# A change to a kernel

A Trainium2 kernel in raw Bass. Each change is traced through the code before it is run; then its result is given, and at the end why.

## The inputs

From the reference program:

~~~python
kernel_name = 'mk_vit_tower_d1_tok_img1024_r4_d50052'
~~~

The reference program's inputs, by name, type and shape:

~~~text
x: float32 [16, 256, 256, 1]
L0_tok_Wa: float32 [1024, 1]
L0_tok_ba: float32 [1]
L0_tok_Wd1: float32 [3072, 3]
L0_tok_bd1: float32 [3]
L0_tok_Wd2: float32 [12288, 3]
L0_tok_bd2: float32 [3]
L0_tok_Wd3: float32 [49152, 3]
L0_tok_bd3: float32 [3]
L0_attn_Wq: float32 [256, 256]
L0_attn_bq: float32 [256]
L0_attn_Wk: float32 [256, 256]
L0_attn_bk: float32 [256]
L0_attn_Wv: float32 [256, 256]
L0_attn_bv: float32 [256]
L0_ffn_w1: float32 [1024, 256]
L0_ffn_b1: float32 [1024]
L0_ffn_w2: float32 [256, 1024]
L0_ffn_b2: float32 [256]
~~~

## The kernel

This version passes the check below. Parts that the changes do not touch are left out, as marked.

~~~python
from contextlib import ExitStack
import concourse.bass as bass
from concourse import mybir
ALU = mybir.AluOpType
ACT = mybir.ActivationFunctionType
AX_X = mybir.AxisListType.X
F32 = mybir.dt.float32
# ... lines 8 to 13 stand in the diff
TOK = 256
E = 256
HEADS = 16
HD = E // HEADS
W = 64
HID = 4 * E
EPS = 1e-5
BIG = 3.0e38
PARTS = ((0, 0), (0, 1), (1, 0), (1, 1), (0, 2), (2, 0))
KROWS = HD * len(PARTS)
# ... lines 24 to 41 stand in the diff
        self.par = c % 2
        self.static = isinstance(r, int)
    def count(self, per, add=0):
        k = per * self.c + add
        return k if self.static else self.r * (2 * per) + k
    def half(self, per, add=0):
        k = per * (self.c // 2) + add
        return k if self.static else self.r * per + k
    def past(self, n):
        return not self.static or self.c >= n
    def back(self, n):
        return Image(self.r, self.c - n)
class Slot:
    def __init__(self, r, s):
        self.r, self.s = r, s
        self.static = isinstance(r, int)
    def image(self, off):
        c, rest = divmod(self.s - off, 8)
        if rest or (self.static and not 0 <= c < IMAGES):
            return None
        return Image(self.r, c)
    def stage(self, name):
        return self.image(OFF[name])
    def heads(self, name):
        for j in range(8):
            i = self.image(OFF[name] + j)
            if i is not None:
                yield i, j
    def pair(self, name):
        k, rest = divmod(self.s - TOFF[name], 16)
        if rest or (self.static and not 0 <= k < PAIRS):
            return None
        return Pair(self.r, k)
class Pair:
    def __init__(self, r, k):
        self.r, self.k = r, k
        self.static = isinstance(r, int)
    def count(self, per, add=0):
        k = per * self.k + add
        return k if self.static else self.r * per + k
    def index(self):
        return self.k if self.static else self.r + self.k
    def past(self, n):
        return not self.static or self.k >= n
# ... lines 86 to 93 left out
def build(nc, x, wqkv, w1, w2, wtok, small, rows, consts, out):
    h_dram = nc.dram_tensor("h_dram", [IMAGES, TOK, E], F32, kind="Internal").ap()
    qk_dram = nc.dram_tensor("qk_dram", [2, 2, 3, E, TOK], BF16, kind="Internal").ap()
    with ExitStack() as ctx:
        def sb(name, shape, dt=F32):
            return ctx.enter_context(nc.sbuf_tensor(name, shape, dt))
        def ps(name, shape):
            return ctx.enter_context(nc.psum_tensor(name, shape, F32))
        def sem(name):
# ... lines 103 to 108 stand in the diff
        small_sb = sb("small_sb", [P, 16])
        rows_sb = sb("rows_sb", [P, 2 * E + 10])
# ... lines 111 to 117 stand in the diff
        logit_scale = consts_sb[:, 2 * P:2 * P + 10]
        gate_scale = consts_sb[:, 2 * P + 10:2 * P + 20]
        bq, bk, b1 = small_sb[:, 0:2], small_sb[:, 2:4], small_sb[:, 4:12]
        phantoms, floor = small_sb[:, 12:14], small_sb[:, 14:16]
        bv, b2, logit_bias = rows_sb[:, 0:E], rows_sb[:, E:2 * E], rows_sb[:, 2 * E:2 * E + 10]
# ... lines 123 to 141 left out
        h1 = sb("h1", [P, 2, 2, E])
        stats = sb("stats", [P, 2, 6])
        mean_var = sb("mean_var", [P, 2, 2])
# ... lines 145 to 151 stand in the diff
        vals = sb("vals", [P, 2, HEADS, 4 * VW])
        maxes = sb("maxes", [P, 2, 2, HEADS])
# ... lines 154 to 161 left out
        res = sb("res", [P, 2, 2, E])
        h2 = sb("h2", [P, 2, 2, E])
        stats2 = sb("stats2", [P, 2, 6])
        mean_var2 = sb("mean_var2", [P, 2, 2])
# ... lines 166 to 172 stand in the diff
        ps_a = ps("ps_a", [P, 2, 512])
# ... lines 174 to 183 stand in the diff
        res_in = [sem(f"res_in{k}") for k in range(2)]
        qk_put = [sem(f"qk_put{k}") for k in range(2)]
        qk_got = [[sem(f"qk_got{g}{k}") for k in range(2)] for g in range(2)]
# ... lines 187 to 205 stand in the diff
                turn, k = divmod(at - back, len(order))
                s8, name = order[k]
                when = slot.s - slot.s % 8 + 8 * turn + s8
                if slot.static and not 0 <= (when - OFF[name]) // 8 < IMAGES:
                    continue
                sem_name, per, add = emptied[name]
                pe.wait_ge(S[sem_name], Slot(slot.r, when).stage(name).count(per, add + 1))
                return
# ... lines 214 to 217 left out
        with nc.Block() as block:
            @block.sync
            def _(sp):
                def load_tokens(dst, image, semaphore):
                    src = h_dram[image.c if image.static else image.r * 2 + image.c]
                    sp.dma_start(dst[:, 0, :], src[0:P, :]).then_inc(semaphore, 16)
                    sp.dma_start(dst[0:W, 1, :], src[3 * W:4 * W, :]).then_inc(semaphore, 16)
# ... lines 225 to 233 stand in the diff
                def body(slot):
                    if (p := slot.pair("x_load")) is not None:
                        if p.past(1):
                            sp.wait_ge(S["cols_split"], p.count(1))
                        sp.dma_start(xb[:], x[p.index()].rearrange("p (a b) -> p a b", a=8)).then_inc(x_in, 16)
                        if p.static and p.k == 0:
                            weights()
                    if (p := slot.pair("h_store")) is not None:
                        sp.wait_ge(S["merged"], p.count(1, 1))
                        for i in range(2):
                            for s in range(2):
                                rows_of = h_dram[p.index() * 2 + i, :, s * P:(s + 1) * P]
                                at = i * W + s * 32
# ... lines 247 to 257 left out
                    for g in range(2):
                        if (i := slot.stage(f"get{g}")) is not None:
                            wait_all(sp, (qk_put[i.par], i.half(32, 32)),
                                     *([(S["sb_done"], i.count(HEADS, -2 * HEADS + 8 * (g + 1)))] if i.past(2) else []))
                            for n, pair_ in enumerate(PARTS):
                                for t in range(2):
                                    src = qk_dram[i.par, t, pair_[t], g * P:(g + 1) * P, :]
# ... lines 265 to 275 left out
                    if (i := slot.stage("store")) is not None:
                        sp.wait_ge(S["final_ready"], i.count(1, 1))
                        dst = out[i.c if i.static else i.r * 2 + i.c]
                        sp.dma_start(dst, final[:]).then_inc(stored, 16)
                run_slots(sp, body)
                sp.wait_ge(h_stored, 64 * PAIRS)
                for k in range(2):
                    sp.wait_ge(qk_put[k], 32 * PAIRS)
                sp.wait_ge(stored, 16 * IMAGES)
            @block.gpsimd
# ... lines 286 to 291 stand in the diff
                    TT(apx, lo[:, 0::2, :], lo[:, 1::2, :], ALU.add)
                    TT(dets[0], lo[:, 0::2, :], lo[:, 1::2, :], ALU.subtract)
                    TT(dets[1], hi[:, 0::2, :], hi[:, 1::2, :], ALU.add)
# ... lines 295 to 305 left out
                def merge_cols(lo, hi, dst):
                    TT = nc.gpsimd.tensor_tensor
                    TT(dst[:, :, 0::2], lo, hi, ALU.add)
# ... lines 309 to 329 stand in the diff
                            nc.gpsimd.tensor_tensor(parts[t][:, 2], rest[t][:], parts[t][:, 1],
                                                    ALU.subtract).then_inc(S[f"{name}_low"], 1)
                    if (i := slot.stage("res")) is not None:
                        pool.wait_ge(S["att_half"], i.count(2, 2))
                        pool.wait_ge(res_in[i.par], i.half(48, 48))
                        if i.past(2):
                            pool.wait_ge(S["final_ready"], i.count(1, -1))
                        nc.gpsimd.tensor_tensor(h2[:, i.par], att[:], res[:, i.par], ALU.add).then_inc(S["h2_ready"], 1)
# ... lines 338 to 370 left out
                    if (p := slot.pair("merge_rows")) is not None:
                        merge_rows(apx1[:], det1, low, high)
                        pool.drain()
                    if (p := slot.pair("merge_cols")) is not None:
                        if p.past(1):
                            pool.wait_ge(h_stored, p.count(64))
                        merge_cols(low[:], high[:], merged)
                        pool.drain().then_inc(S["merged"], 1)
# ... lines 379 to 385 stand in the diff
                                act.wait_ge(S["up_done"], i.count(4, n + 1))
                                if n == 0 and i.past(1):
# ... lines 388 to 391 left out
                    for i, j in slot.heads("sb"):
                        for h in (2 * j, 2 * j + 1):
# ... lines 394 to 396 left out
                            if i.past(1) or h >= 4:
                                act.wait_ge(S["pv_done"], i.count(HEADS, h - 3))
# ... lines 399 to 404 stand in the diff
                            if i.past(1):
                                act.wait_ge(row_in[g][1 - i.par], i.back(1).half(16, 16))
                            nc.scalar.activation(neg_max_row[:, g, :], row_ps[g], ACT.Copy).then_inc(S["row_ready"], 1)
                    if (i := slot.stage("tr2")) is not None:
# ... lines 409 to 435 stand in the diff
                            nc.scalar.activation(parts[t][:, 1], rest[t][:], ACT.Copy).then_inc(S[f"{name}_mid"], 1)
                    if (i := slot.stage("mt1")) is not None:
                        act.wait_ge(S["neg_max_ready"], i.count(2, 2))
                        nc.scalar.activation(ghost[:, i.par], ghost_in[:, i.par], ACT.Exp).then_inc(S["ghost_ready"], 1)
                    if (i := slot.stage("v")) is not None:
                        act.wait_ge(S["vals_in"], i.count(1, 1))
                        v = vals[:, i.par]
# ... lines 443 to 476 stand in the diff
                            dve.wait_ge(S["sa_done"], i.count(HEADS, h + 1))
# ... lines 478 to 483 stand in the diff
                                if p.static and p.k == 0:
                                    dve.wait_ge(tok_w_in, 16)
# ... lines 486 to 512 left out
                    if (p := slot.pair("gates")) is not None:
# ... lines 514 to 523 left out
                        dve.drain()
                        V.tensor_tensor(gate[:], gate[:], gate_scale, ALU.mult)
                        dve.drain()
                    if (p := slot.pair("scale")) is not None:
                        for l, dets in enumerate((det1, det2, det3)):
                            for b in range(3):
# ... lines 530 to 550 stand in the diff
                            dve.wait_ge(S["max_done"], i.count(HEADS, 8 * g + 8))
                            if g == 0 and i.past(2):
# ... lines 553 to 556 left out
                            dve.drain()
                            V.tensor_scalar(ghost_in[:, i.par, :, hs], neg_max[:, i.par, :, hs], 0.0, None,
                                            ALU.min).then_inc(S["neg_max_ready"], 1)
                    for g in range(2):
                        if (i := slot.stage(f"ae{g}")) is not None:
# ... lines 562 to 572 left out
                            for b in range(2):
                                last = V.tensor_tensor(att[:, b, g * P:(g + 1) * P].rearrange("p (h d) -> p h d", d=HD),
# ... lines 575 to 577 left out
                    if (i := slot.stage("ln2_stats")) is not None:
# ... lines 579 to 581 left out
                        dve.drain()
                        V.bn_aggr(mean_var2[:, 0], stats2[:, 0])
                        V.bn_aggr(mean_var2[:, 1], stats2[:, 1]).then_inc(S["stats2_ready"], 1)
# ... lines 585 to 636 stand in the diff
                    mm(dst[:, 0:128], q[:, 0:128], k[:, 0:128], start=True, stop=True)
                    mm(dst[W:P, 128:192], q[:, 64:128], k[:, 128:192], start=True, stop=True)
                    mm(dst[:, 192:320], q[:, 128:256], k[:, 128:256], start=True, stop=True)
                    mm(dst[W:P, 320:384], q[:, 192:256], k[:, 64:128], start=True, stop=True).then_inc(S["sa_done"], 1)
                def scores_by_key(i, h):
                    q, k, dst = stack[0][:, i.par, h, :], stack[1][:, i.par, h, :], ps_b[:, h % 2, :]
# ... lines 643 to 645 left out
                    mm(dst[W:P, 256:320], k[:, 64:128], q[:, 192:256], start=True, stop=True).then_inc(S["sb_done"], 1)
                def attend(i, h):
                    pr, v = probs[:, h % 4, :], vals[:, i.par, h, :]
                    dst = ps_o[:, h // 8, (h % 8) * 2 * VW:(h % 8 + 1) * 2 * VW]
                    mm(dst[:, 0:VW], pr[:, 0:128], v[:, 0:VW], start=(h % 8 == 0), stop=False, skip_group_check=True)
                    mm(dst[:, VW:2 * VW], pr[:, 128:256], v[:, VW:2 * VW], start=False, stop=False, skip_group_check=True)
# ... lines 652 to 657 stand in the diff
                            if h % 8 == 0:
                                pe.wait_ge(row_in[h // 8][i.par], i.half(16, 16))
                            if i.past(1) or h >= 2:
                                pe.wait_ge(S["exp_done"], i.count(HEADS, h - 1))
                            if not i.past(2) and h == 0:
                                pe.wait_ge(S["vals_set"], 1)
# ... lines 664 to 678 left out
                            attend(i, h)
                    def wait_down():
# ... lines 681 to 725 stand in the diff
                            pe.wait_ge(S["neg_max_ready"], i.count(2, n + 1))
                            wait_bank(pe, slot, name)
                            for b in range(2):
                                last = nc.tensor.transpose(row_ps[n][:, b * P:(b + 1) * P],
# ... lines 730 to 746 stand in the diff
                                for f in range(HID // P):
                                    last = mm(g[:, b * E:(b + 1) * E], hid_q[:, f, b * P:(b + 1) * P], w2_q[:, f, :],
                                              start=(f == 0), stop=(f == HID // P - 1))
                            last.then_inc(S["down_done"], 1)
                    if len(names) < 2:
# ... lines 752 to 760 stand in the diff
           L0_attn_Wq, L0_attn_bq, L0_attn_Wk, L0_attn_bk, L0_attn_Wv, L0_attn_bv,
           L0_ffn_w1, L0_ffn_b1, L0_ffn_w2, L0_ffn_b2):
# ... lines 763 to 788 left out
    rows = np.concatenate([on_all(v) for v in (L0_attn_bv, L0_ffn_b2, L0_tok_bd3, L0_tok_bd2, L0_tok_bd1, L0_tok_ba)], axis=1)
    level = np.array([1, 1, 1, 2, 2, 2, 3, 3, 3, 3], np.float32)
    image_of = np.arange(P) // 64
    consts = np.concatenate([np.eye(P, dtype=np.float32), (image_of[:, None] == image_of[None]).astype(np.float32),
                             np.broadcast_to(0.5 ** level, (P, 10)).astype(np.float32),
                             np.broadcast_to(0.25 ** level, (P, 10)).astype(np.float32)], axis=1)
# ... lines 795 to 804 left out
~~~

## The check

Each version is built for the chip and then run in the instruction-level simulator with its race detector on. The run must end, and the outputs must be finite and agree with the reference within bounds. A version can fail by a data race, a semaphore race, a deadlock, NaN or inf, wrong values, a read of memory that it has not written, or a refusal by the build. The simulator fills memory that was never written with NaN and refuses most reads of bytes that still belong to an earlier tile. The race detector takes semaphore waits and drains, with what follows from them, as order. Queue order serves between TensorE's matmuls and transposes, except in the row-tile case below; on another engine it does not order a compute instruction's write after an earlier compute instruction's read, whatever the distance. It also counts as data races, when nothing orders them, two engines on one PSUM bank and 32-partition quadrant, reads included; two matmuls from different row tiles of one tiling mode into one bank and quadrant; and two Pool instructions in which different Q7 cores both read or both write the same 16 partitions, the cores being counted from each operand's start partition. A wait on an engine's compute instruction covers its earlier compute instructions. Most reads of SBUF or PSUM bytes last written under another tensor's name are refused, padding included.

## Change 1, to the kernel above

~~~diff
--- before.py
+++ after.py
@@ -8,6 +8,7 @@
 BF16 = mybir.dt.bfloat16
 FP16 = mybir.dt.float16
 FP8 = mybir.dt.float8e4
+I32 = mybir.dt.int32
 P = 128
 IMAGES = 16
 PAIRS = IMAGES // 2
@@ -24,18 +25,24 @@
 VW = HD + 1
 XC = 8 * 128
 D1, D2, D3, DA = 0, 768, 960, 1008
-OFF = dict(load_h=-7, ln1_stats=-5, ln1_rstd=-4, ln1_norm=-2, tr1=0, qt=1, q_mid=2, q_low=3, kt=2, k_mid=4, k_low=5,
-           put_q=4, put_k=6, get0=8, get1=12, sa=12, v=15, max0=16, mt0=17, max1=20, mt1=21, load_res=22, sb=20, pv=21,
-           ae0=25, ae1=29, res=30, ln2_stats=31, ln2_rstd=32, ln2_norm=33, tr2=34, up0=35, up1=36, up2=37, up3=38,
-           down=40, out_add=41, store=42)
-TOFF = dict(x_load=-28, wave_cols=-25, wave_rows=-24, wave_deep=-23, dot0=-22, dot1=-21, dot2=-20, dots_deep=-19,
+OFF = dict(load_h=-8, ln1_stats=-5, ln1_rstd=-4, ln1_norm=-3, n1_hi=-2, n1_lo=-1, tr1=0, qt=1, q_rest=2, q_mid=3,
+           q_low=4, put_q=5, kt=3, k_rest=4, k_mid=5, k_low=6, put_k=7, get0=9, get1=13, sa=12, v=12, max0=16, mt0=17,
+           max1=20, mt1=21, load_res=22, sb=20, pv=21, ae0=25, ae1=29, res=30, ln2_stats=31, ln2_rstd=32, ln2_norm=33,
+           n2_hi=34, n2_lo=35, tr2=36, up0=37, up1=38, up2=39, up3=40, down=42, out_add=43, store=44)
+TOFF = dict(x_load=-28, wave_cols=-25, wave_rows=-24, wave_deep=-23, dot0=-21, dot1=-20, dot2=-19, dots_deep=-18,
             dots_deeper=-18, sums=-17, logits=-16, expo=-15, gates=-14, scale=-13, merge_deep=-12, merge_rows=-11,
             merge_cols=-10, h_store=-9)
 FIRST_SLOT = min(TOFF.values())
 FIRST_ROUND, LAST_ROUND = 3, 6
 LAST_SLOT = 8 * (IMAGES - 1) + max(OFF.values())
-GENERAL = ((0, "tr1", 0), (0, "down", 1), (1, "qt", 0), (1, "mt0", 1), (2, "tr2", 1), (2, "kt", 0), (3, "up0", 1),
-           (4, "up1", 0), (5, "up2", 1), (5, "mt1", 0), (6, "up3", 0), (7, "v", 1))
+W_MAX, W_SCALE, W_SPLIT = -12, -11, -10
+GENERAL = ((0, "up3", 1), (0, "tr1", 0), (1, "qt", 1), (1, "mt0", 0), (2, "down", 0), (3, "kt", 1), (4, "v", 0),
+           (4, "tr2", 1), (5, "up0", 0), (5, "mt1", 1), (6, "up1", 1), (7, "up2", 0))
+BANK = {name: bank for _, name, bank in GENERAL}
+HI_LO = ((0, 0), (0, 1), (1, 0))
+N_SCALE = 2.0 ** 11
+W_TOP = 2.0 ** 14
+W_LEAST = 2.0 ** -100
 class Image:
     def __init__(self, r, c):
         self.r, self.c = r, c
@@ -103,6 +110,13 @@
             return ctx.enter_context(nc.semaphore(name))
         wqkv_sb = sb("wqkv_sb", [P, 3, 2, E])
         w1_sb = sb("w1_sb", [P, 2, HID])
+        wqkv_16 = sb("wqkv_16", [P, 2, 3, 2, E], FP16)
+        w1_16 = sb("w1_16", [P, 2, 2, HID], FP16)
+        w_abs = sb("w_abs", [P, 2, 4])
+        w_top = sb("w_top", [4, 4])
+        w_diag = sb("w_diag", [4, 8])
+        w_scale = sb("w_scale", [P, 8])
+        ones4 = sb("ones4", [4, P])
         w2_raw = sb("w2_raw", [P, HID // P, E])
         w2_q = sb("w2_q", [P, HID // P, E], FP8)
         wtok_sb = sb("wtok_sb", [P, 3 * DA + 16])
@@ -111,7 +125,9 @@
         consts_sb = sb("consts_sb", [P, 2 * P + 20])
         b2_q = sb("b2_q", [P, E], FP16)
         ident_bf = sb("ident_bf", [P, P], BF16)
+        ident_16 = sb("ident_16", [P, P], FP16)
         minus_half = sb("minus_half", [P, 2])
+        n_scale = sb("n_scale", [P, 2])
         eps = sb("eps", [P, 2])
         ident = consts_sb[:, 0:P]
         same_image = consts_sb[:, P:2 * P]
@@ -145,7 +161,8 @@
         var_eps = sb("var_eps", [P, 2])
         rstd = sb("rstd", [P, 2])
         n1 = sb("n1", [P, 2, E])
-        n1t = sb("n1t", [P, 2, 2, 6 * W])
+        n1_16 = sb("n1_16", [P, 2, 2, E], FP16)
+        n1t = sb("n1t", [P, 2, 2, 2, 6 * W], FP16)
         parts = [sb(f"parts_{t}", [P, 3, 2, TOK], BF16) for t in "qk"]
         rest = [sb(f"rest_{t}", [P, 2, TOK]) for t in "qk"]
         stack = [sb(f"stack_{t}", [KROWS + 1, 2, HEADS, TOK], BF16) for t in "qk"]
@@ -166,7 +183,8 @@
         var_eps2 = sb("var_eps2", [P, 2])
         rstd2 = sb("rstd2", [P, 2])
         n2 = sb("n2", [P, 2, E])
-        n2t = sb("n2t", [P, 2, TOK])
+        n2_16 = sb("n2_16", [P, 2, 2, E], FP16)
+        n2t = sb("n2t", [P, 2, 2, TOK], FP16)
         hid_q = sb("hid_q", [P, HID // P, TOK], FP8)
         mlp_q = sb("mlp_q", [P, 2, E], FP16)
         final = sb("final", [P, 2, E])
@@ -174,10 +192,11 @@
         ps_b = ps("ps_b", [P, 2, 512])
         ps_o = ps("ps_o", [P, 2, 512])
         ps_g = ps("ps_g", [P, 2, 512])
-        row_ps = [ps_g[:, 1 - g, 0:P].bitcast(BF16)[0:8, :] for g in range(2)]
-        sums_ps = ps_g[:, 0, 0:10]
+        row_ps = [ps_g[:, BANK[f"mt{g}"], 0:P].bitcast(BF16)[0:8, :] for g in range(2)]
+        sums_ps = ps_g[:, BANK["up3"], 0:10]
         w_in = sem("w_in")
         tok_w_in = sem("tok_w_in")
+        const_in = sem("const_in")
         x_in = sem("x_in")
         h_stored = sem("h_stored")
         h1_in = [sem(f"h1_in{k}") for k in range(2)]
@@ -187,19 +206,19 @@
         row_in = [[sem(f"row_in{g}{k}") for k in range(2)] for g in range(2)]
         stored = sem("stored")
         S = {n: sem(n) for n in (
-            "setup_dve", "vals_set",
+            "setup_dve", "vals_set", "w_abs_in", "w_abs_done", "w_diag_in", "w_scale_done", "w_scale_in", "w_hi", "w_lo",
             "cols_split", "waved", "dotted", "sums_done", "logits_in", "logits_ok", "expo_done", "scaled", "merged",
             "stats1", "rstd1_ready", "n1_ready", "tr1_done", "n1t_ready", "qt_done", "kt_done",
-            "q_high", "k_high", "q_rest", "k_rest", "q_mid", "k_mid", "q_low", "k_low",
+            "q_full", "k_full", "n1_hi", "n1_lo", "n2_hi", "n2_lo", "scale1", "scale2", "q_rest", "k_rest", "q_mid", "k_mid", "q_low", "k_low",
             "v_done", "vals_in", "vals_ready", "sa_done", "max_done", "neg_max_ready", "mt_done", "row_ready", "ghost_ready",
             "sb_done", "exp_done", "pv_done", "att_half", "h2_ready", "stats2_ready", "rstd2_ready", "n2_ready",
             "tr2_done", "n2t_ready", "up_done", "relu_done", "down_done", "mlp_ready", "final_ready", "pool_step", "eps1", "eps2")}
-        emptied = {"tr1": ("n1t_ready", 1, 0), "qt": ("q_rest", 1, 0), "kt": ("k_rest", 1, 0), "v": ("vals_in", 1, 0),
+        emptied = {"tr1": ("n1t_ready", 1, 0), "qt": ("q_full", 1, 0), "kt": ("k_full", 1, 0), "v": ("vals_in", 1, 0),
                    "mt0": ("row_ready", 2, 0), "mt1": ("row_ready", 2, 1), "tr2": ("n2t_ready", 1, 0),
                    "up0": ("relu_done", 4, 0), "up1": ("relu_done", 4, 1), "up2": ("relu_done", 4, 2),
                    "up3": ("relu_done", 4, 3), "down": ("mlp_ready", 1, 0)}
         def wait_bank(pe, slot, stage):
-            bank = dict((n, b) for _, n, b in GENERAL)[stage]
+            bank = BANK[stage]
             order = [(s, n) for s, n, b in GENERAL if b == bank]
             at = [n for _, n in order].index(stage)
             for back in range(1, 60):
@@ -225,9 +244,9 @@
                     sp.dma_start(dst[W:P, 1, :], src[2 * W:3 * W, :]).then_inc(semaphore, 16)
                 def weights():
                     sp.dma_start(wtok_sb[:], wtok).then_inc(tok_w_in, 16)
-                    sp.dma_start(consts_sb[:], consts).then_inc(w_in, 16)
+                    sp.dma_start(consts_sb[:], consts).then_inc(const_in, 16)
                     sp.dma_start(small_sb[:], small).then_inc(w_in, 16)
-                    sp.dma_start(rows_sb[:], rows).then_inc(w_in, 16)
+                    sp.dma_start(rows_sb[:], rows).then_inc(const_in, 16)
                     sp.dma_start(wqkv_sb[:], wqkv).then_inc(w_in, 16)
                     sp.dma_start(w1_sb[:], w1).then_inc(w_in, 16)
                     sp.dma_start(w2_raw[:], w2).then_inc(w_in, 16)
@@ -286,6 +305,7 @@
             def _(pool):
                 nc.gpsimd.memset(minus_half[:], -0.5)
                 nc.gpsimd.memset(eps[:], EPS)
+                nc.gpsimd.memset(n_scale[:], N_SCALE)
                 pool.drain()
                 def split_rows(lo, hi, dets, apx):
                     TT = nc.gpsimd.tensor_tensor
@@ -309,21 +329,27 @@
                     return TT(dst[:, :, 1::2], lo, hi, ALU.subtract)
                 lo2, hi2 = low[:, 0:4, 0:32], high[:, 0:4, 0:32]
                 lo3, hi3 = low[:, 0:2, 0:16], high[:, 0:2, 0:16]
-                def inverse_std(mv, ve, rs, chain, i, done):
+                def inverse_std(mv, ve, rs, chain, chain2, i, done):
                     nc.gpsimd.tensor_tensor(ve[:], mv[:, :, 1], eps[:], ALU.add).then_inc(chain, 1)
                     pool.wait_ge(chain, i.count(1, 1))
-                    nc.gpsimd.tensor_tensor(rs[:], ve[:], minus_half[:], ALU.pow).then_inc(done, 1)
+                    nc.gpsimd.tensor_tensor(ve[:], ve[:], minus_half[:], ALU.pow).then_inc(chain2, 1)
+                    pool.wait_ge(chain2, i.count(1, 1))
+                    nc.gpsimd.tensor_tensor(rs[:], ve[:], n_scale[:], ALU.mult).then_inc(done, 1)
                 def body(slot):
                     if (i := slot.stage("ln1_rstd")) is not None:
                         pool.wait_ge(S["stats1"], i.count(1, 1))
                         if i.past(1):
                             pool.wait_ge(S["n1_ready"], i.count(1))
-                        inverse_std(mean_var, var_eps, rstd, S["eps1"], i, S["rstd1_ready"])
+                        inverse_std(mean_var, var_eps, rstd, S["eps1"], S["scale1"], i, S["rstd1_ready"])
                     if (i := slot.stage("ln2_rstd")) is not None:
                         pool.wait_ge(S["stats2_ready"], i.count(1, 1))
                         if i.past(1):
                             pool.wait_ge(S["n2_ready"], i.count(1))
-                        inverse_std(mean_var2, var_eps2, rstd2, S["eps2"], i, S["rstd2_ready"])
+                        inverse_std(mean_var2, var_eps2, rstd2, S["eps2"], S["scale2"], i, S["rstd2_ready"])
+                    for n, src, dst in ((1, n1, n1_16), (2, n2, n2_16)):
+                        if (i := slot.stage(f"n{n}_lo")) is not None:
+                            pool.wait_ge(S[f"n{n}_hi"], i.count(1, 1))
+                            nc.gpsimd.tensor_tensor(dst[:, 1], src[:], dst[:, 0], ALU.subtract).then_inc(S[f"n{n}_lo"], 1)
                     for t, name in enumerate("qk"):
                         if (i := slot.stage(f"{name}_low")) is not None:
                             pool.wait_ge(S[f"{name}_mid"], i.count(1, 1))
@@ -379,7 +405,14 @@
                 run_slots(pool, body)
             @block.scalar
             def _(act):
+                def weights_hi():
+                    act.wait_ge(S["w_scale_in"], 1)
+                    for m in range(3):
+                        nc.scalar.activation(wqkv_16[:, 0, m], wqkv_sb[:, m], ACT.Copy, scale=w_scale[:, m:m + 1])
+                    nc.scalar.activation(w1_16[:, 0], w1_sb[:], ACT.Copy, scale=w_scale[:, 3:4]).then_inc(S["w_hi"], 1)
                 def body(slot):
+                    if slot.static and slot.s == W_SPLIT:
+                        weights_hi()
                     def wait_up():
                         for n in range(4):
                             if (i := slot.stage(f"up{n}")) is not None:
@@ -399,6 +432,13 @@
                             nc.scalar.activation(probs[:, h % 4, :], ps_b[:, h % 2, 0:320], ACT.Exp).then_inc(S["exp_done"], 1)
                     if not list(slot.heads("sb")):
                         wait_up()
+                    for n, bank in enumerate(BANK[f"up{k}"] for k in range(4)):
+                        if (i := slot.stage(f"up{n}")) is not None:
+                            for k in range(2):
+                                f = 2 * n + k
+                                last = nc.scalar.activation(hid_q[:, f, :], ps_g[:, bank, k * TOK:(k + 1) * TOK], ACT.Relu,
+                                                            bias=b1[:, f:f + 1], scale=w_scale[:, 7:8], saturate=False)
+                            last.then_inc(S["relu_done"], 1)
                     for g in range(2):
                         if (i := slot.stage(f"mt{g}")) is not None:
                             act.wait_ge(S["mt_done"], i.count(2, g + 1))
@@ -409,27 +449,28 @@
                         act.wait_ge(S["tr2_done"], i.count(1, 1))
                         if i.past(1):
                             act.wait_ge(S["up_done"], i.count(4))
-                        nc.scalar.activation(n2t[:], ps_g[:, 1, :].rearrange("p (e t) -> p e t", e=2),
-                                             ACT.Copy).then_inc(S["n2t_ready"], 1)
+                        src = ps_g[:, BANK["tr2"], :].bitcast(FP16).rearrange("p (s e t) -> p s e t", s=2, e=2)
+                        nc.scalar.activation(n2t[:], src, ACT.Copy).then_inc(S["n2t_ready"], 1)
                     if (i := slot.stage("tr1")) is not None:
                         act.wait_ge(S["tr1_done"], i.count(1, 1))
                         if i.past(2):
                             act.wait_ge(S["v_done"], i.count(1, -1))
-                        src = ps_g[:, 0, :].rearrange("p (e t) -> p e t", e=2)
-                        nc.scalar.activation(n1t[:, i.par, :, 0:TOK], src, ACT.Copy)
-                        nc.scalar.activation(n1t[:, i.par, :, TOK:5 * W], src[:, :, 2 * W:3 * W],
+                        src = ps_g[:, BANK["tr1"], :].bitcast(FP16).rearrange("p (s e t) -> p s e t", s=2, e=2)
+                        nc.scalar.activation(n1t[:, i.par, :, :, 0:TOK], src, ACT.Copy)
+                        nc.scalar.activation(n1t[:, i.par, :, :, TOK:5 * W], src[:, :, :, 2 * W:3 * W],
                                              ACT.Copy).then_inc(S["n1t_ready"], 1)
-                    for t, (name, bias, bank) in enumerate((("q", bq, 0), ("k", bk, 0))):
+                    for t, (name, bias) in enumerate((("q", bq), ("k", bk))):
                         if (i := slot.stage(f"{name}t")) is not None:
                             act.wait_ge(S[f"{name}t_done"], i.count(1, 1))
                             if i.past(1):
                                 act.wait_ge(qk_put[1 - i.par], i.back(1).half(32, 32))
-                            if not i.past(1):
-                                act.wait_ge(S["setup_dve"], 1)
-                            for e in range(2):
-                                last = nc.scalar.activation(parts[t][:, 0, e, :], ps_g[:, bank, e * TOK:(e + 1) * TOK],
-                                                            ACT.Identity, bias=bias[:, e:e + 1])
-                            last.then_inc(S[f"{name}_high"], 1)
+                                act.wait_ge(S[f"{name}_low"], i.count(1))
+                            for dst in (parts[t][:, 0], rest[t]):
+                                for e in range(2):
+                                    last = nc.scalar.activation(dst[:, e, :], ps_g[:, BANK[f"{name}t"], e * TOK:(e + 1) * TOK],
+                                                                ACT.Identity, bias=bias[:, e:e + 1],
+                                                                scale=w_scale[:, 4 + t:5 + t])
+                            last.then_inc(S[f"{name}_full"], 1)
                     for t, name in enumerate("qk"):
                         if (i := slot.stage(f"{name}_mid")) is not None:
                             act.wait_ge(S[f"{name}_rest"], i.count(1, 1))
@@ -443,34 +484,76 @@
                         nc.scalar.activation(v[0:W, :, 2 * VW:2 * VW + HD], v[0:W, :, VW:VW + HD], ACT.Copy)
                         nc.scalar.activation(v[W:P, :, 3 * VW:3 * VW + HD], v[W:P, :, 0:HD],
                                              ACT.Copy).then_inc(S["vals_ready"], 1)
-                    for n, bank in enumerate((1, 0, 1, 0)):
-                        if (i := slot.stage(f"up{n}")) is not None:
-                            for k in range(2):
-                                f = 2 * n + k
-                                last = nc.scalar.activation(hid_q[:, f, :], ps_g[:, bank, k * TOK:(k + 1) * TOK], ACT.Relu,
-                                                            bias=b1[:, f:f + 1], saturate=False)
-                            last.then_inc(S["relu_done"], 1)
+                    for n, src, dst in ((1, n1, n1_16), (2, n2, n2_16)):
+                        if (i := slot.stage(f"n{n}_hi")) is not None:
+                            act.wait_ge(S[f"n{n}_ready"], i.count(1, 1))
+                            if i.past(1):
+                                act.wait_ge(S[f"tr{n}_done"], i.count(1))
+                            nc.scalar.activation(dst[:, 0], src[:], ACT.Copy).then_inc(S[f"n{n}_hi"], 1)
                 run_slots(act, body)
             @block.vector
             def _(dve):
                 V = nc.vector
-                V.memset(ps_a[:], -BIG)
-                V.memset(vals[:], 0.0)
-                V.memset(stack[1][KROWS:KROWS + 1, :, :, :], 1.0)
-                dve.drain()
-                for c in (VW - 1, 2 * VW - 1):
-                    V.memset(vals[:, :, :, c:c + 1], 1.0)
-                V.memset(vals[0:W, :, :, 3 * VW - 1:3 * VW], 1.0)
-                V.memset(vals[W:P, :, :, 4 * VW - 1:4 * VW], 1.0)
-                dve.drain().then_inc(S["vals_set"], 1)
-                dve.wait_ge(w_in, 96)
-                V.tensor_copy(ident_bf[:], ident)
-                V.tensor_scalar(wqkv_sb[:, 0], wqkv_sb[:, 0], float(HD) ** -0.5, None, ALU.mult)
-                V.tensor_scalar(bq, bq, float(HD) ** -0.5, None, ALU.mult)
-                V.tensor_copy(w2_q[:], w2_raw[:], saturate=False)
-                V.tensor_copy(b2_q[:], b2)
-                dve.drain().then_inc(S["setup_dve"], 1)
+                def memory():
+                    V.memset(ps_a[:], -BIG)
+                    V.memset(vals[:], 0.0)
+                    V.memset(stack[1][KROWS:KROWS + 1, :, :, :], 1.0)
+                    dve.drain()
+                    for c in (VW - 1, 2 * VW - 1):
+                        V.memset(vals[:, :, :, c:c + 1], 1.0)
+                    V.memset(vals[0:W, :, :, 3 * VW - 1:3 * VW], 1.0)
+                    V.memset(vals[W:P, :, :, 4 * VW - 1:4 * VW], 1.0)
+                    dve.drain().then_inc(S["vals_set"], 1)
+                def weights_max():
+                    dve.wait_ge(w_in, 64)
+                    V.memset(ones4[:], 1.0)
+                    V.tensor_copy(ident_bf[:], ident)
+                    V.tensor_copy(ident_16[:], ident)
+                    flat = wqkv_sb[:].rearrange("p m k e -> p m (k e)")
+                    flat1 = w1_sb[:].rearrange("p k e -> p (k e)")
+                    for n, op in enumerate((ALU.max, ALU.min)):
+                        V.tensor_reduce(w_abs[:, n, 0:3], flat, AX_X, op)
+                        V.tensor_reduce(w_abs[:, n, 3:4], flat1, AX_X, op)
+                    dve.drain()
+                    V.tensor_scalar(w_abs[:, 1], w_abs[:, 1], -1.0, None, ALU.mult)
+                    dve.drain()
+                    V.tensor_tensor(w_abs[:, 0], w_abs[:, 0], w_abs[:, 1], ALU.max)
+                    dve.drain().then_inc(S["w_abs_in"], 1)
+                def weights_scale():
+                    dve.wait_ge(S["w_abs_done"], 1)
+                    V.tensor_reduce(w_top[:, 0:1], ps_g[0:4, 0, 0:P], AX_X, ALU.max)
+                    dve.drain()
+                    V.tensor_scalar(w_top[:, 1:2], w_top[:, 0:1], W_LEAST, None, ALU.max)
+                    dve.drain()
+                    V.tensor_scalar(w_top[:, 2:3].bitcast(I32), w_top[:, 1:2].bitcast(I32), 0x7F800000, None, ALU.bitwise_and)
+                    dve.drain()
+                    V.reciprocal(w_top[:, 3:4], w_top[:, 2:3])
+                    dve.drain()
+                    V.tensor_scalar(w_diag[:, 0:4], ident[0:4, 0:4], w_top[:, 3:4], W_TOP, ALU.mult, ALU.mult)
+                    V.tensor_scalar(w_diag[:, 4:8], ident[0:4, 0:4], w_top[:, 2:3], 1.0 / (W_TOP * N_SCALE), ALU.mult, ALU.mult)
+                    dve.drain().then_inc(S["w_diag_in"], 1)
+                    dve.wait_ge(S["w_scale_done"], 1)
+                    V.tensor_copy(w_scale[:], ps_g[:, 0, 0:8])
+                    dve.drain()
+                    V.tensor_scalar(w_scale[:, 4:5], w_scale[:, 4:5], float(HD) ** -0.5, None, ALU.mult)
+                    V.tensor_scalar(bq, bq, float(HD) ** -0.5, None, ALU.mult)
+                    dve.drain().then_inc(S["w_scale_in"], 1)
+                def weights_lo():
+                    dve.wait_ge(S["w_hi"], 1)
+                    for m in range(3):
+                        V.scalar_tensor_tensor(out=wqkv_16[:, 1, m], in0=wqkv_sb[:, m], scalar=w_scale[:, m:m + 1],
+                                               in1=wqkv_16[:, 0, m], op0=ALU.mult, op1=ALU.subtract)
+                    V.scalar_tensor_tensor(out=w1_16[:, 1], in0=w1_sb[:], scalar=w_scale[:, 3:4], in1=w1_16[:, 0],
+                                           op0=ALU.mult, op1=ALU.subtract)
+                    V.tensor_copy(w2_q[:], w2_raw[:], saturate=False)
+                    V.tensor_copy(b2_q[:], b2)
+                    dve.drain().then_inc(S["setup_dve"], 1)
                 def body(slot):
+                    if slot.static:
+                        for when, step in ((W_MAX, weights_max), (W_SCALE, weights_scale), (W_SPLIT, weights_lo),
+                                           (W_SPLIT, memory)):
+                            if slot.s == when:
+                                step()
                     def maximum(k):
                         for i, j in slot.heads("sa"):
                             h = 2 * j + k
@@ -478,6 +561,21 @@
                             V.tensor_reduce(maxes[:, i.par, :, h], ps_a[:, h % 2, 0:384].rearrange("p (b k) -> p b k", b=2),
                                             AX_X, ALU.max).then_inc(S["max_done"], 1)
                     maximum(0)
+                    if (i := slot.stage("ln1_stats")) is not None:
+                        dve.wait_ge(h1_in[i.par], i.half(48, 48))
+                        for b in range(2):
+                            V.bn_stats(stats[:, b], h1[:, i.par, b, :])
+                        dve.drain()
+                        V.bn_aggr(mean_var[:, 0], stats[:, 0])
+                        V.bn_aggr(mean_var[:, 1], stats[:, 1]).then_inc(S["stats1"], 1)
+                    if (i := slot.stage("ln1_norm")) is not None:
+                        dve.wait_ge(S["rstd1_ready"], i.count(1, 1))
+                        if i.past(1):
+                            dve.wait_ge(S["n1_lo"], i.count(1))
+                        for b in range(2):
+                            last = V.tensor_scalar(n1[:, b], h1[:, i.par, b, :], mean_var[:, b, 0:1], rstd[:, b:b + 1],
+                                                   ALU.subtract, ALU.mult)
+                        last.then_inc(S["n1_ready"], 1)
                     for o in range(3):
                         if (p := slot.pair(f"dot{o}")) is not None:
                             if o == 0:
@@ -530,21 +628,6 @@
                                 V.tensor_scalar(dets[b], dets[b], gate[:, 3 * l + b:3 * l + b + 1], None, ALU.mult)
                         V.tensor_scalar(apx3, apx3, gate[:, 9:10], None, ALU.mult)
                         dve.drain().then_inc(S["scaled"], 1)
-                    if (i := slot.stage("ln1_stats")) is not None:
-                        dve.wait_ge(h1_in[i.par], i.half(48, 48))
-                        for b in range(2):
-                            V.bn_stats(stats[:, b], h1[:, i.par, b, :])
-                        dve.drain()
-                        V.bn_aggr(mean_var[:, 0], stats[:, 0])
-                        V.bn_aggr(mean_var[:, 1], stats[:, 1]).then_inc(S["stats1"], 1)
-                    if (i := slot.stage("ln1_norm")) is not None:
-                        dve.wait_ge(S["rstd1_ready"], i.count(1, 1))
-                        if i.past(1):
-                            dve.wait_ge(S["tr1_done"], i.count(1))
-                        for b in range(2):
-                            last = V.tensor_scalar(n1[:, b], h1[:, i.par, b, :], mean_var[:, b, 0:1], rstd[:, b:b + 1],
-                                                   ALU.subtract, ALU.mult)
-                        last.then_inc(S["n1_ready"], 1)
                     for g in range(2):
                         if (i := slot.stage(f"max{g}")) is not None:
                             hs = slice(8 * g, 8 * g + 8)
@@ -585,52 +668,55 @@
                     if (i := slot.stage("ln2_norm")) is not None:
                         dve.wait_ge(S["rstd2_ready"], i.count(1, 1))
                         if i.past(1):
-                            dve.wait_ge(S["tr2_done"], i.count(1))
+                            dve.wait_ge(S["n2_lo"], i.count(1))
                         for b in range(2):
                             last = V.tensor_scalar(n2[:, b], h2[:, i.par, b, :], mean_var2[:, b, 0:1], rstd2[:, b:b + 1],
                                                    ALU.subtract, ALU.mult)
                         last.then_inc(S["n2_ready"], 1)
                     maximum(1)
-                    for t, (name, bias, bank) in enumerate((("q", bq, 0), ("k", bk, 0))):
-                        if (i := slot.stage(f"{name}t")) is not None:
-                            dve.wait_ge(S[f"{name}_high"], i.count(1, 1))
-                            if i.past(1):
-                                dve.wait_ge(S[f"{name}_low"], i.count(1))
-                            for e in range(2):
-                                last = V.scalar_tensor_tensor(out=rest[t][:, e, :], in0=ps_g[:, bank, e * TOK:(e + 1) * TOK],
-                                                              scalar=bias[:, e:e + 1], in1=parts[t][:, 0, e, :],
-                                                              op0=ALU.add, op1=ALU.subtract)
-                            last.then_inc(S[f"{name}_rest"], 1)
+                    for t, name in enumerate("qk"):
+                        if (i := slot.stage(f"{name}_rest")) is not None:
+                            dve.wait_ge(S[f"{name}_full"], i.count(1, 1))
+                            V.tensor_tensor(rest[t][:], rest[t][:], parts[t][:, 0], ALU.subtract).then_inc(S[f"{name}_rest"], 1)
                     if (i := slot.stage("v")) is not None:
                         dve.wait_ge(S["v_done"], i.count(1, 1))
                         if i.past(2):
                             dve.wait_ge(S["pv_done"], i.count(HEADS, -HEADS))
                         for b in range(2):
-                            last = V.tensor_tensor(vals[:, i.par, :, b * VW:b * VW + HD],
-                                                   ps_g[:, 1, b * E:(b + 1) * E].rearrange("p (h d) -> p h d", d=HD),
-                                                   bv.rearrange("p (h d) -> p h d", d=HD), ALU.add)
+                            last = V.scalar_tensor_tensor(
+                                out=vals[:, i.par, :, b * VW:b * VW + HD],
+                                in0=ps_g[:, BANK["v"], b * E:(b + 1) * E].rearrange("p (h d) -> p h d", d=HD),
+                                scalar=w_scale[:, 6:7], in1=bv.rearrange("p (h d) -> p h d", d=HD), op0=ALU.mult, op1=ALU.add)
                         last.then_inc(S["vals_in"], 1)
                     if (p := slot.pair("sums")) is not None:
                         dve.wait_ge(S["sums_done"], p.count(1, 1))
+                        if p.static and p.k == 0:
+                            dve.wait_ge(const_in, 32)
                         V.tensor_tensor(logit[:], sums_ps, logit_scale, ALU.mult).then_inc(S["logits_in"], 1)
                     if (i := slot.stage("down")) is not None:
                         dve.wait_ge(S["down_done"], i.count(1, 1))
                         if i.past(1):
                             dve.wait_ge(S["final_ready"], i.count(1))
                         for b in range(2):
-                            last = V.tensor_tensor(mlp_q[:, b], ps_g[:, 1, b * E:(b + 1) * E], b2_q[:], ALU.add)
+                            last = V.tensor_tensor(mlp_q[:, b], ps_g[:, BANK["down"], b * E:(b + 1) * E], b2_q[:], ALU.add)
                         last.then_inc(S["mlp_ready"], 1)
                 run_slots(dve, body)
             @block.tensor
             def _(pe):
                 mm = nc.tensor.matmul
                 def general(stage):
-                    return ps_g[:, dict((n, b) for _, n, b in GENERAL)[stage], :]
+                    return ps_g[:, BANK[stage], :]
                 def transposes(src, dst):
-                    for e in range(2):
-                        for b in range(2):
-                            last = nc.tensor.transpose(dst[:, e * TOK + b * P:e * TOK + (b + 1) * P],
-                                                       src[:, b, e * P:(e + 1) * P], ident)
+                    dst = dst.bitcast(FP16).rearrange("p (s e b t) -> p s e b t", s=2, e=2, b=2)
+                    for part in range(2):
+                        for e in range(2):
+                            for b in range(2):
+                                last = nc.tensor.transpose(dst[:, part, e, b, :], src[:, part, b, e * P:(e + 1) * P], ident_16[:])
+                    return last
+                def product(dst, weights, tokens):
+                    for n, (a, b) in enumerate(HI_LO):
+                        for k in range(2):
+                            last = mm(dst, weights(a, k), tokens(b, k), start=(n + k == 0), stop=(n == len(HI_LO) - 1 and k == 1))
                     return last
                 def scores_by_query(i, h):
                     q, k, dst = stack[0][0:KROWS, i.par, h, :], stack[1][0:KROWS, i.par, h, :], ps_a[:, h % 2, :]
@@ -652,6 +738,12 @@
                     mm(dst[W:P, :], pr[:, 256:320], v[:, 2 * VW:4 * VW], start=False, stop=True,
                        skip_group_check=True).then_inc(S["pv_done"], 1)
                 def body(slot):
+                    if slot.static and slot.s == W_MAX:
+                        pe.wait_ge(S["w_abs_in"], 1)
+                        nc.tensor.transpose(ps_g[0:4, 0, 0:P], w_abs[:, 0], ident).then_inc(S["w_abs_done"], 1)
+                    if slot.static and slot.s == W_SCALE:
+                        pe.wait_ge(S["w_diag_in"], 1)
+                        mm(ps_g[:, 0, 0:8], ones4[:], w_diag[:], start=True, stop=True).then_inc(S["w_scale_done"], 1)
                     def heads(j8):
                         for i, j in slot.heads("sb"):
                             h = 2 * j + j8
@@ -681,45 +773,42 @@
                         if (i := slot.stage("down")) is not None:
                             pe.wait_ge(S["relu_done"], i.count(4, 4))
                             wait_bank(pe, slot, "down")
+                    wait_down()
                     heads(0)
                     names = [name for s8, name, bank in GENERAL if (slot.s - s8) % 8 == 0]
                     for n, name in enumerate(names):
                         if n == 1:
-                            wait_down()
                             heads(1)
                         i = slot.stage(name)
                         if i is None:
                             continue
                         g = general(name)
                         if name == "tr1":
-                            pe.wait_ge(S["n1_ready"], i.count(1, 1))
+                            pe.wait_ge(S["n1_lo"], i.count(1, 1))
                             wait_bank(pe, slot, name)
-                            if (p := Slot(slot.r, slot.s - 1).pair("sums")) is not None:
-                                pe.wait_ge(S["logits_in"], p.count(1, 1))
-                            transposes(n1, g).then_inc(S["tr1_done"], 1)
+                            if not i.past(1):
+                                pe.wait_ge(S["setup_dve"], 1)
+                            transposes(n1_16, g).then_inc(S["tr1_done"], 1)
                         elif name in ("qt", "kt"):
                             t = "qk".index(name[0])
                             pe.wait_ge(S["n1t_ready"], i.count(1, 1))
                             wait_bank(pe, slot, name)
-                            if name == "qt" and not i.past(1):
-                                pe.wait_ge(S["setup_dve"], 1)
                             for e in range(2):
-                                for k in range(2):
-                                    n = n1t[:, i.par, k, :]
-                                    dst = g[:, e * TOK:(e + 1) * TOK]
-                                    if t == 0:
-                                        rhs = n[:, 0:TOK]
-                                    else:
-                                        rhs = n.rearrange("p (a t) -> p a t", a=2)[:, :, 0:P]
-                                        dst = dst.rearrange("p (b t) -> p b t", b=2)
-                                    last = mm(dst, wqkv_sb[:, t, k, e * P:(e + 1) * P], rhs, start=(k == 0), stop=(k == 1))
+                                dst = g[:, e * TOK:(e + 1) * TOK]
+                                if t == 0:
+                                    def tokens(part, k):
+                                        return n1t[:, i.par, part, k, 0:TOK]
+                                else:
+                                    dst = dst.rearrange("p (b t) -> p b t", b=2)
+                                    def tokens(part, k):
+                                        return n1t[:, i.par, part, k, :].rearrange("p (a t) -> p a t", a=2)[:, :, 0:P]
+                                last = product(dst, lambda part, k: wqkv_16[:, part, t, k, e * P:(e + 1) * P], tokens)
                             last.then_inc(S[f"{name}_done"], 1)
                         elif name == "v":
                             wait_bank(pe, slot, name)
                             for b, at in ((0, 0), (1, 3 * W)):
-                                for k in range(2):
-                                    last = mm(g[:, b * E:(b + 1) * E], n1t[:, i.par, k, at:at + P], wqkv_sb[:, 2, k, :],
-                                              start=(k == 0), stop=(k == 1))
+                                last = product(g[:, b * E:(b + 1) * E], lambda part, k: n1t[:, i.par, part, k, at:at + P],
+                                               lambda part, k: wqkv_16[:, part, 2, k, :])
                             last.then_inc(S["v_done"], 1)
                         elif name in ("mt0", "mt1"):
                             n = int(name[2])
@@ -730,17 +819,19 @@
                                                            neg_max[:, i.par, b, 8 * n:8 * n + 8], ident_bf[:])
                             last.then_inc(S["mt_done"], 1)
                         elif name == "tr2":
-                            pe.wait_ge(S["n2_ready"], i.count(1, 1))
+                            pe.wait_ge(S["n2_lo"], i.count(1, 1))
                             wait_bank(pe, slot, name)
-                            transposes(n2, g).then_inc(S["tr2_done"], 1)
+                            transposes(n2_16, g).then_inc(S["tr2_done"], 1)
                         elif name in ("up0", "up1", "up2", "up3"):
                             n = int(name[2])
                             pe.wait_ge(S["n2t_ready"], i.count(1, 1))
                             wait_bank(pe, slot, name)
+                            if n == 3 and (p := Slot(slot.r, slot.s - 1).pair("sums")) is not None:
+                                pe.wait_ge(S["logits_in"], p.count(1, 1))
                             for f in (2 * n, 2 * n + 1):
-                                for k in range(2):
-                                    last = mm(g[:, (f % 2) * TOK:(f % 2 + 1) * TOK], w1_sb[:, k, f * P:(f + 1) * P],
-                                              n2t[:, k, :], start=(k == 0), stop=(k == 1))
+                                last = product(g[:, (f % 2) * TOK:(f % 2 + 1) * TOK],
+                                               lambda part, k: w1_16[:, part, k, f * P:(f + 1) * P],
+                                               lambda part, k: n2t[:, part, k, :])
                             last.then_inc(S["up_done"], 1)
                         else:
                             for b in range(2):
@@ -752,9 +843,9 @@
                         heads(1)
                     if (p := slot.pair("sums")) is not None:
                         if p.static and p.k == 0:
-                            pe.wait_ge(S["setup_dve"], 1)
+                            pe.wait_ge(const_in, 32)
                         pe.wait_ge(S["dotted"], p.count(1, 1))
-                        wait_bank(pe, Slot(slot.r, slot.s + 1), "tr1")
+                        wait_bank(pe, Slot(slot.r, slot.s + 1), "up3")
                         mm(sums_ps, same_image, dots[:], start=True, stop=True).then_inc(S["sums_done"], 1)
                 run_slots(pe, body)
 def kernel(x, L0_tok_Wa, L0_tok_ba, L0_tok_Wd1, L0_tok_bd1, L0_tok_Wd2, L0_tok_bd2, L0_tok_Wd3, L0_tok_bd3,
~~~

### Trace

1. The diff, in order.
   - Constants: I32 added. OFF, TOFF and GENERAL rescheduled, BANK made. Bank 0 takes tr1, mt0, down, v, up0, up2; bank 1 takes up3, qt, kt, tr2, mt1, up1.
   - Buffers: `wqkv_16`, `w1_16`, `w_abs`, `w_top`, `w_diag`, `w_scale`, `ones4`, `ident_16`, `n_scale`, `n1_16`, `n2_16`; `n1t` and `n2t` become FP16 pairs.
   - `sums_ps` moves to `BANK["up3"]` = 1; `row_ps` follows BANK.
   - Semaphores: `const_in`, weight-scaling steps, `q_full`/`k_full`, n hi/lo, scale1/scale2.
   - Sync: consts and rows now count on `const_in`.
   - Pool: a third step in `inverse_std`, and the n lo parts.
   - ACT: hi weights, scaled evacuations, n hi parts, relu moved.
   - DVE: setup split over slots -12, -11, -10; LN1 moved; rest made from SBUF; v scaled.
   - PE: FP16 transposes, three-term `product`, setup matmuls, and the `logits_in` wait moved from tr1 to up3.

2. Constant loads. `w_in` now counts small, wqkv, w1 and w2: 4 x 16 = 64, as `dve.wait_ge(w_in, 64)` expects. Does `V.tensor_copy(ident_bf[:], ident)` read consts unguarded? At slot -17 pair 0 makes DVE run `dve.wait_ge(const_in, 32)` and PE run `pe.wait_ge(const_in, 32)`. Both precede slot -12. That closes ident, rows and the DVE read of `b2`.

3. Weight scaling. DVE finishes `w_abs` with a drain and increments `w_abs_in`. PE transposes [128,4] into 4x128 of bank 0. DVE waits `w_abs_done`, reduces, forms the diagonals, and PE broadcasts them with `ones4`, K=4, giving [128,8]. ACT waits `w_scale_in`, which also covers the `w_in` wait and the scaled `bq`. DVE waits `w_hi`, then writes the lo parts and increments `setup_dve`. Each wait points to an earlier step, so no cycle. The first tr1 waits `setup_dve`, which orders `ident_16`, both weight parts and the DVE read of bank 0.

4. Range. The exponent mask gives a power of two e with max|w| < 2e, so scaled weights stay below 2^15. Normalised rows of 256 values have magnitude below 16, so times 2^11 they also stay below 2^15. FP16 holds both. The product carries 2^25/e; columns 4:8 of `w_diag` hold e/2^25, the inverse. ACT computes `func(scale * in + bias)`, so the bias is added after descaling. How the builder encodes the integer immediate 0x7F800000 is not shown; by the Trainium skill (DVE scalar operands) a raw-bit immediate is a 32-bit pattern, which is what the mask needs.

5. FP16 transposes. A bank is 512 fp32 = 1024 FP16 = 2x2x2x128. Each output run is 128 aligned elements, so the pairwise 2-byte transpose write described in the Trainium skill (PSUM) lands every element in place. ACT reads it as s=2, e=2, t=256, which matches.

6. n chain. DVE writes n1 after `n1_lo` of the previous image; ACT writes hi after `n1_ready` and the previous `tr1_done`; Pool writes lo after `n1_hi`; PE waits `n1_lo`. Slots for image 0: -5, -4, -3, -2, -1, 0. Ordered. In `inverse_std` each dependent Pool step waits on its own semaphore, and the next image's write of `ve` comes after `n1_ready`. Closed.

7. rest/parts. ACT writes both after `qk_put` and `q_low` of the previous image; DVE subtracts after `q_full`; ACT mid waits `q_rest`; Pool low waits `q_mid`. Closed. `q_full` is then the bank-emptied signal, and DVE no longer reads that bank.

8. v at slot 8c+12. DVE waits for all `pv_done` of image c-2, whose last heads fall at 8(c-2)+28, the same slot. PE runs v as name 0, then `heads(1)`, and those need no result from DVE's v step in that slot. No cycle shows.

9. `sums_ps` in bank 1. Pair k writes at slot -17+16k: -17, -1, 15, 31, and so on. DVE reads it near the end of its body in `V.tensor_tensor(logit[:], sums_ps, ...)` and increments `logits_in`. Which PE instruction next writes bank 1, and does it wait for that read? The only wait is `if n == 3 and (p := Slot(slot.r, slot.s - 1).pair("sums")) is not None`, inside the up branch, after `if i is None: continue`.

10. By hand for pair 1 at slot -1. At slot 0, up3 has offset 40: divmod(-40, 8) gives c = -5, static, so `stage` returns None and the loop continues. The `logits_in` wait is not issued. tr1 of image 0 runs in bank 0. At slot 1, qt of image 0 writes all 512 columns of bank 1. Its waits are `n1t_ready` >= 1 and `wait_bank`. The latter walks back to up3, up1, mt1, tr2, kt and earlier qt, all below image 0, and issues nothing.

11. Could another chain order the DVE read before qt? `n1t_ready` comes from ACT after `tr1_done`. PE's tr1 waited for `n1_lo`, reaching back to DVE at slot -3, and for `setup_dve` at slot -10. DVE's read is at slot -1, later than both. ACT's expo for pair 1 is slot 1 (-15+16), after its tr1 evacuation at slot 0. sa heads, whose results DVE consumes, begin at slot 12. PE's own sum matmul is only queue-ordered against qt and says nothing about the DVE read. So qt's write of `ps_g[:, 1, 0:512]` and DVE's read of `ps_g[:, 1, 0:10]` are unordered: same bytes, same bank and quadrants.

12. Later pairs. At slots 16 and 32 up3 is image -3 and -1, also absent. There sa is active and `max_done` waits may cover the read, but those PE lines are left out. At slot 48 up3 is image 1, so the wait exists from there. The old code was safe at slot -1 because tr1 of image 0 existed at slot 0 and carried the wait in the bank it shared with sums.

13. Space. New buffers add about 19 KiB per partition (6144 + 8192 + 2048 + 2048 + 256 + 512 and small ones), with `n1t` and `n2t` unchanged in bytes. The full total cannot be formed.

14. Weighing. The arithmetic and weight setup close on the printed lines. Step 10 leaves a PE write against a DVE read of bank 1 without order on any schedule, early in the run. A race report is forecast; wrong logits are only a possible consequence behind it. The remaining doubt is a build refusal, such as space or the integer immediate.

Verdict before the run: it fails with a data race (chance of passing: 6 in 100).

### Result

The version failed with a data race.

~~~text
PsumBankConflict: PSUM bank conflict (core 0): PE WRITE(ps_g) and the earlier DVE READ(ps_g) both use PSUM bank 7, partitions 0-31, and nothing orders them: the earlier instruction is DVE instruction #99 and engine PE is only synchronized with DVE instructions through #98.
Prior Instruction I-3050 : DVE TensorTensor wait:S[sums_done]>=2 out=[dt.float32@logit_set:[[10, 128], [1, 10]]] in=[dt.float32@ps_g_set+512:[[1024, 128], [1, 10]], dt.float32@consts_sb_set+256:[[276, 128], [1, 10]]] op=AluOpType.mult  update:S[logits_in]++1
Current Instruction I-4541 :  PE Matmult wait:S[n1t_ready]>=1 out=[dt.float32@ps_g_set+512:[[1024, 128], [1, 256]]] in=[dt.float16@n1t_set:[[3072, 128], [1, 256]], dt.float16@wqkv_16_set:[[3072, 128], [1, 128]]] start_tensor_calc=True stop_tensor_calc=False tile_size=(128, 128) tile_position=(0, 0) 
~~~

## Trying a fix

Step 10 found this fault: DVE I-3050, waiting for `sums_done` >= 2, is the read of pair 1, and PE I-4541 is `qt` of image 0 in bank 7. A repair can issue the `logits_in` wait at the `up3` turn even where `up3` has no image.

~~~diff
--- before.py
+++ after.py
@@ -781,4 +781,6 @@
                             heads(1)
                         i = slot.stage(name)
+                        if name == "up3" and (p := Slot(slot.r, slot.s - 1).pair("sums")) is not None:
+                            pe.wait_ge(S["logits_in"], p.count(1, 1))
                         if i is None:
                             continue
@@ -827,6 +829,4 @@
                             pe.wait_ge(S["n2t_ready"], i.count(1, 1))
                             wait_bank(pe, slot, name)
-                            if n == 3 and (p := Slot(slot.r, slot.s - 1).pair("sums")) is not None:
-                                pe.wait_ge(S["logits_in"], p.count(1, 1))
                             for f in (2 * n, 2 * n + 1):
                                 last = product(g[:, (f % 2) * TOK:(f % 2 + 1) * TOK],
~~~

Every pair's sums stand one slot before an `up3` turn, so the wait now precedes the next write of bank 1, whether that is `up3` or `qt`, also at slots 16 and 32. DVE's read needs only the sums matmul queued earlier on PE, so no cycle should arise. The build and space already passed. What remains is a fault hidden behind this one: a left-out wait under the new schedule, or the numerical bounds. Chance of passing: 72 in 100.

The patched version passed the check.

The run confirms the cause and the patch; the patched version was not run on a chip. The patch cures the fault. At slots 0, 16 and 32, where `up3` has no image, the wait also holds what `heads(1)` issues and `tr1` in bank 0, so that overlap with the read is given up. The forecast's "needs only the sums matmul" is false: pair 0 also waits for `const_in`, and DVE's earlier work comes first. Its "whether that is `up3` or `qt`" does not fit pair 0 either: there the next write of bank 1 is the sums matmul of pair 1, which the wait at slot -16 also precedes.

## Why change 1 failed

The rule, from the check: two engines on one PSUM bank and 32-partition quadrant need order, reads included. `wait_bank` cannot supply it for the sums, because `emptied` has no entry for them.

Before the change the sums shared bank 0 with `tr1`, whose image 0 exists at slot 0 and carried the `logits_in` wait.

A chip is exposed too: the matmul covers the ten columns being read, and the Trainium skill's PSUM page says overlapping accesses raise `PSUM_COLLISION` and spoil reads. Whether the two accesses overlap in time there was not tested.

The trace in hindsight. The forecast was right; steps 9 to 11 decided it.

Step 7 is false where it says "DVE no longer reads that bank": `qt` and `kt` use bank 1, and DVE reads `sums_ps` there, as step 9 itself states. What ended is DVE's reading of the `qt` and `kt` results from PSUM for `rest`.

Step 11 omits PE's `dotted` wait before the sums matmul. That wait reaches later DVE work than slot -3, likely up to #98, but still not the read.

Step 12's doubt about slots 16 and 32 rests on left-out lines. The patched version issues the wait in those slots too. The failing version was built and reached the race check, which already settled the space total and the integer immediate for the build.

To carry over. When a PSUM region moves to another bank and its release wait moves into a different stage's branch, evaluate that branch in the first slots: if the stage has no image there, its wait is not issued, and the next writer of the bank is unguarded unless another wait orders it after the read.
